# A change to a kernel

A Trainium2 kernel in raw Bass. Each change is traced through the code before it is run; then its result is given, and at the end why.

## The inputs

From the reference program:

~~~python
kernel_name = 'mk_conv_attn_hybrid_d2_conv_nhwc384_0b9d5f'
~~~

The reference program's inputs, by name, type and shape:

~~~text
x: float32 [8, 32, 32, 384]
L0_conv_qkv_w: float32 [384, 1152]
L0_conv_qkv_b: float32 [1152]
L0_conv_proj_w: float32 [384, 384]
L0_conv_proj_b: float32 [384]
L0_conv_rel_pos_h: float32 [63, 64]
L0_conv_rel_pos_w: float32 [63, 64]
L1_attn_Wq: float32 [384, 384]
L1_attn_Wk: float32 [384, 384]
L1_attn_Wv: float32 [384, 384]
L1_attn_Wo: float32 [384, 384]
L1_attn_bo: float32 [384]
L1_ffn_c_fc_1: float32 [1536, 32]
L1_ffn_c_fc_2: float32 [1, 12]
L1_ffn_c_proj_1: float32 [32, 1536]
L1_ffn_c_proj_2: float32 [12, 1]
~~~

## The kernel

This version passes the check below. Parts that the changes do not touch are left out, as marked.

~~~python
from contextlib import ExitStack
import concourse.bass as bass
from concourse import mybir
F32 = mybir.dt.float32
F16 = mybir.dt.float16
BF16 = mybir.dt.bfloat16
ALU = mybir.AluOpType
ACT = mybir.ActivationFunctionType
AX = mybir.AxisListType
P = 128
IMG = 32
T = IMG * IMG
NT = T // P
C = 384
NC_ = C // P
NH = 6
HD = 64
NPAIR = NH // 2
BANK = 512
# ... lines 20 to 23 left out
FA, FB = 32, 12
# ... lines 25 to 28 left out
RING = 4
# ... lines 30 to 49 left out
def allocate(nc, ctx, m):
    def sb(name, shape, dt):
        return ctx.enter_context(nc.sbuf_tensor(name, shape, dt))
# ... lines 53 to 60 left out
    m.bo = [sb(f"bo{n}", [P, C], F32) for n in range(2)]
    m.rel_hi = sb("rel_hi", [P, 2, NREL], F16)
    m.rel_lo = sb("rel_lo", [P, 2, NREL], F16)
# ... lines 64 to 80 left out
    m.qa = sb("qa", [P, NH, T], F16)
    m.qb = sb("qb", [P, NH, T], F16)
# ... lines 83 to 86 left out
    m.p32 = sb("p32", [P, RING, 2, BANK], F32)
# ... lines 88 to 99 left out
    m.ps = ctx.enter_context(nc.psum_tensor("ps", [P, 8, BANK], F32))
class Stage:
    def __init__(self, nc, ctx, name, sems):
        self.nc, self.ctx, self.name = nc, ctx, name
        self.sems = [ctx.enter_context(nc.semaphore(f"{name}_{s}")) for s in sems]
# ... lines 105 to 109 left out
def constants(nc, ctx, m, d, stored):
# ... lines 111 to 119 left out
    for i, w in enumerate((d.wq, d.wk, d.wv)):
        pieces.append((w.rearrange("(k p) n -> p k n", p=P), m.wqkv_hi[1][:, :, i * C:(i + 1) * C], m.wqkv_lo[1][:, :, i * C:(i + 1) * C]))
# ... lines 122 to 130 left out
    st = Stage(nc, ctx, "const", ["tables_in", "biases_in", "bias_hi", "hi_done", "lo_done", "filled", "shaped", "rel_mm", "rel_out", "rel_hi", "c1_mm",
                                  "c1_out", "c1_hi", "cp_mm", "cp_out"])
    with st as (block, tables_in, biases_in, bias_hi, hi_done, lo_done, filled, shaped, rel_mm, rel_out, rel_hi, c1_mm, c1_out, c1_hi, cp_mm, cp_out):
        @block.sync
        def _(sp):
# ... lines 136 to 140 left out
            for i, (src, _, _) in enumerate(pieces):
                if i >= NS:
                    sp.wait_ge(lo_done, i - NS + 1)
                sp.dma_start(stage[i % NS], src).then_inc(loads[i % NS], 16)
        @block.scalar
        def _(act):
            act.dma_start(m.bqk[:, :], d.qkv_b[0:2 * C].rearrange("(m p) -> p m", p=P), allow_slow_non_contiguous=True).then_inc(biases_in, 16)
            for dst, src in ((m.bv, d.qkv_b[2 * C:3 * C]), (m.bo[0], d.proj_b), (m.bo[1], d.bo),
                             (m.cf2, d.c_fc_2.rearrange("a b -> (a b)")), (m.cp2, d.c_proj_2.rearrange("a b -> (a b)"))):
                act.dma_start(dst[:, :], src.partition_broadcast(P)).then_inc(biases_in, 16)
            act.dma_start(m.xin[:, :, :], d.x_tiles[0]).then_inc(biases_in, 16)
            for i, (_, hi, _) in enumerate(pieces):
                act.wait_ge(loads[i % NS], 16 * (i // NS + 1))
                nc.scalar.activation(hi, stage[i % NS], ACT.Copy).then_inc(hi_done, 1)
            act.wait_ge(cp_mm, NF)
            nc.scalar.activation(m.cp[:, :, :], m.ps[:, 4, 0:NF * FA].rearrange("p (a b) -> p a b", a=NF), ACT.Copy).then_inc(cp_out, 1)
            act.wait_ge(c1_mm, NF)
            nc.scalar.activation(c1f, m.ps[0:FA, 1:4, :].rearrange("p a b -> p (a b)"), ACT.Copy).then_inc(c1_out, 1)
            act.wait_ge(biases_in, 16 * 7)
        @block.vector
        def _(dve):
            for i, (_, hi, lo) in enumerate(pieces):
                dve.wait_ge(hi_done, i + 1)
                nc.vector.tensor_tensor(lo, stage[i % NS], hi, ALU.subtract).then_inc(lo_done, 1)
            dve.wait_ge(rel_mm, 2)
            nc.vector.tensor_scalar(relf, m.ps[:, 0, 0:2 * NREL].rearrange("p (a b) -> p a b", a=2), 1.0 / SCALE, None, ALU.mult).then_inc(rel_out, 1)
            dve.wait_ge(rel_out, 1)
            nc.vector.tensor_copy(m.rel_hi[:, :, :], relf).then_inc(rel_hi, 1)
            dve.wait_ge(rel_hi, 1)
            nc.vector.tensor_tensor(m.rel_lo[:, :, :], relf, m.rel_hi[:, :, :], ALU.subtract)
# ... lines 171 to 174 left out
            nc.vector.tensor_tensor(m.c1[2 * FA:3 * FA, :], c1f, m.c1[0:FA, :], ALU.subtract)
# ... lines 176 to 178 left out
            nc.vector.tensor_copy(m.bv16[IMG:IMG + 1, :], m.bv[IMG:IMG + 1, :]).then_inc(bias_hi, 1)
            dve.wait_ge(bias_hi, 1)
            nc.vector.tensor_tensor(m.bv16[IMG:IMG + 1, :], m.bv[IMG:IMG + 1, :], m.bv16[IMG:IMG + 1, :], ALU.subtract)
            nc.vector.tensor_tensor(m.spread[:, :].rearrange("p (a b) -> p a b", b=FB), m.spread[:, :].rearrange("p (a b) -> p a b", b=FB),
                                    m.cp2[:, :].unsqueeze(1).broadcast_to([P, FA, FB]), ALU.mult)
        @block.gpsimd
        def _(pool):
# ... lines 186 to 190 left out
            def carve(ap, op, fill_value, base, pattern, mult):
                nc.gpsimd.affine_select(out=ap, in_=ap, compare_op=op, fill=fill_value, base=base, pattern=pattern,
                                        channel_multiplier=mult).then_inc(filled, 1)
# ... lines 194 to 209 left out
            for k in range(NC_):
                gk = m.group[:, k, :].rearrange("p (g r) -> p g r", r=GC)
                carve(gk, ALU.is_ge, 0.0, k * P, [[-GC, C // GC], [0, GC]], 1)
            for k in range(NC_):
                gk = m.group[:, k, :].rearrange("p (g r) -> p g r", r=GC)
                carve(gk, ALU.is_ge, 0.0, GC - 1 - k * P, [[GC, C // GC], [0, GC]], -1)
            for base_h in (HD, 0):
                s = slice(0, NPAIR) if base_h == HD else slice(NPAIR, NH)
                kh = m.ka0[base_h:base_h + IMG, s, :].rearrange("p s (a b) -> p s a b", a=IMG)
                kw = m.ka0[base_h + IMG:base_h + 2 * IMG, s, :].rearrange("p s (a b) -> p s a b", a=IMG)
                carve(kh, ALU.not_equal, 1.0, 0, [[0, NPAIR], [-1, IMG], [0, IMG]], 1)
                carve(kw, ALU.not_equal, 1.0, 0, [[0, NPAIR], [0, IMG], [-1, IMG]], 1)
# ... lines 222 to 226 left out
        def _(pe):
            pe.wait_ge(shaped, 1)
            pe.wait_ge(tables_in, 16 * 6)
            for i in range(2):
                nc.tensor.matmul(m.ps[:, 0, i * NREL:(i + 1) * NREL], rel2[:, 2 * i:2 * i + 2, :].rearrange("p a b -> p (a b)"), anti,
                                 start=True, stop=True).then_inc(rel_mm, 1)
# ... lines 233 to 236 left out
def semaphores(nc, ctx, prefix, names):
    return {n: ctx.enter_context(nc.semaphore(f"{prefix}_{n}")) for n in names.split()}
# ... lines 239 to 242 left out
class Norm:
    def __init__(self, nc, ctx, m, name):
        self.nc, self.m = nc, m
        self.s = semaphores(nc, ctx, name, "transposed copied stats agg mean_mm mean_out dev dev2 var_mm var_eps rstd shift normed hi lo")
        self.mean_g, self.dev, self.tvar, self.veps, self.rstd, self.shift = (m.small[:, i, 0:NC_] for i in range(6))
        self.temp = [buf[:, NC_ - 1, :].bitcast(F32) for buf in (m.hT, m.lT)]
# ... lines 249 to 251 left out
    def transposes(self, pe, n, bank):
        c, hf = n // 2, n % 2
        for t in range(4 * hf, 4 * hf + 4):
            mm = self.nc.tensor.transpose(self.m.ps[:, bank, (t % 4) * P:(t % 4 + 1) * P], self.m.xin[:, t, c * P:(c + 1) * P], self.m.ident[:, :])
        return mm
    def copy(self, act, n, bank):
        self.nc.scalar.activation(self.unit(n), tiles(self.m.ps[:, bank, :]), ACT.Copy).then_inc(self.s["copied"], 1)
# ... lines 259 to 263 left out
    def average(self, pe, bank, value):
        for i in range(NC_):
            for k in range(NC_):
                mm = self.nc.tensor.matmul(self.m.ps[:, bank, i:i + 1], self.m.group[:, k, i * P:(i + 1) * P], value(k),
                                           start=(k == 0), stop=(k == NC_ - 1))
        return mm
# ... lines 270 to 274 left out
    def deviations(self, dve):
        nc, s, m = self.nc, self.s, self.m
        nc.vector.tensor_tensor(self.dev, m.gmv[:, :, 0], self.mean_g, ALU.subtract).then_inc(s["dev"], 1)
        dve.wait_ge(s["dev"], 1)
        nc.vector.tensor_tensor(self.tvar, self.dev, self.dev, ALU.mult).then_inc(s["dev"], 1)
        dve.wait_ge(s["dev"], 2)
        nc.vector.tensor_tensor(self.tvar, self.tvar, m.gmv[:, :, 1], ALU.add).then_inc(s["dev2"], 1)
# ... lines 282 to 284 left out
    def eps(self, dve, bank):
        return self.nc.vector.tensor_scalar(self.veps, self.m.ps[:, bank, 0:NC_], 1e-5, None, ALU.add)
    def root(self, pool):
        self.nc.gpsimd.tensor_tensor(self.rstd, self.veps, self.m.minus_half[:, 0:NC_], ALU.pow).then_inc(self.s["rstd"], 1)
    def shifts(self, dve):
        dve.wait_ge(self.s["rstd"], 1)
        self.nc.vector.scalar_tensor_tensor(self.shift, self.mean_g, -1.0, self.rstd, ALU.mult, ALU.mult).then_inc(self.s["shift"], 1)
    def normalise(self, act, n):
# ... lines 293 to 295 left out
        if n >= 2:
            act.wait_ge(s["lo"], n - 1)
        self.nc.scalar.activation(tiles(self.temp[n % 2]), self.unit(n), ACT.Identity, scale=self.rstd[:, c:c + 1],
                                  bias=self.shift[:, c:c + 1]).then_inc(s["normed"], 1)
    def high(self, act, n):
        c, hf = n // 2, n % 2
        act.wait_ge(self.s["normed"], n + 1)
        self.nc.scalar.activation(self.m.xin_hi(c, 4 * hf, 4 * hf + 4), tiles(self.temp[n % 2]), ACT.Copy).then_inc(self.s["hi"], 1)
    def low(self, pool, n):
        c, hf = n // 2, n % 2
        half = slice(4 * hf, 4 * hf + 4)
        pool.wait_ge(self.s["hi"], n + 1)
        self.nc.gpsimd.tensor_tensor(self.m.xin_lo(c, 4 * hf, 4 * hf + 4), tiles(self.temp[n % 2]), self.m.xin_hi(c, 4 * hf, 4 * hf + 4),
                                     ALU.subtract).then_inc(self.s["lo"], 1)
def first_image(nc, ctx, m, norm, qkv):
    s = norm.s
    with nc.Block() as block:
        @block.tensor
        def _(pe):
# ... lines 315 to 318 left out
            pe.wait_ge(s["lo"], 2 * NC_)
            for i in range(2 * NPAIR):
                qkv.pair_products(pe, i)
        @block.scalar
        def _(act):
# ... lines 324 to 329 left out
            for i in range(2 * NPAIR):
                qkv.pair_high(act, i)
        @block.vector
        def _(dve):
# ... lines 334 to 346 left out
            for i in range(2 * NPAIR):
                qkv.pair_low(dve, i)
        @block.gpsimd
        def _(pool):
            pool.wait_ge(s["var_eps"], 1)
            norm.root(pool)
            for n in range(2 * NC_):
                norm.low(pool, n)
# ... lines 355 to 361 stand in the diff
        self.bank = (6, 4, 2, 4, 2, 4) if layer == 0 else (0, 2, 4, 6, 0, 2)
        self.before = (0, 0, 0, 4, 6, 8) if layer == 0 else (0, 0, 0, 0, 2, 4)
    def high(self, k, t0, t1):
        return self.m.xin_hi(k, t0, t1) if self.layer == 0 else self.m.hT[:, k, t0 * P:t1 * P]
    def low(self, k, t0, t1):
        return self.m.xin_lo(k, t0, t1) if self.layer == 0 else self.m.lT[:, k, t0 * P:t1 * P]
    def out2(self, i):
        return flat(self.m.ps[:, self.bank[i]:self.bank[i] + 2, :])
    def pair_products(self, pe, i, input_ready=None, part=(0, 2 * 3 * NC_)):
        nc, m, s = self.nc, self.m, self.s
        if self.before[i] and part[0] == 0:
            pe.wait_ge(s["lo"], self.before[i])
# ... lines 374 to 378 left out
        for n, j in order[part[0]:part[1]]:
# ... lines 380 to 382 left out
            mm = nc.tensor.matmul(m.ps[:, self.bank[i] + j, :], w[:, k, i * P:(i + 1) * P], x(k, 4 * j, 4 * j + 4),
                                  start=(n == 0), stop=(n == len(steps) - 1))
        if part[1] == len(order):
            mm.then_inc(s["mm"], 1)
# ... lines 387 to 390 left out
    def pair_high(self, act, i, heads=(0, 1)):
        nc, m, s = self.nc, self.m, self.s
        act.wait_ge(s["mm"], i + 1)
        for e in heads:
            h = 2 * (i % NPAIR) + e
            dst = m.qa if i < NPAIR else self.ka
            if self.layer == 0:
                nc.scalar.activation(dst[own(h), slot(h), :], self.out2(i)[own(h), :], ACT.Identity, bias=m.bqk[own(h), i:i + 1]).then_inc(s["hi"], 1)
            else:
                nc.scalar.activation(dst[own(h), slot(h), :], self.out2(i)[own(h), :], ACT.Copy).then_inc(s["hi"], 1)
    def pair_low(self, dve, i, heads=(0, 1)):
        nc, m, s, layer = self.nc, self.m, self.s, self.layer
        for e in heads:
            h = 2 * (i % NPAIR) + e
            is_q = i < NPAIR
            src = m.qa if is_q else self.ka
            if layer == 0:
                dst = m.qb[own(h), slot(h), :] if is_q else m.kc[own(h), slot(h), :]
            else:
                dst = m.qa[other(h), slot(h), :] if is_q else m.kc[own(h), slot(h), :]
            dve.wait_ge(s["hi"], 2 * i + e + 1)
            if layer == 0:
                last = nc.vector.scalar_tensor_tensor(dst, self.out2(i)[own(h), :], m.bqk[own(h), i:i + 1], src[own(h), slot(h), :],
                                                      ALU.add, ALU.subtract)
            else:
                last = nc.vector.tensor_tensor(dst, self.out2(i)[own(h), :], src[own(h), slot(h), :], ALU.subtract)
            if is_q:
                last = nc.vector.tensor_copy(m.qc[own(h), slot(h), :], src[own(h), slot(h), :])
            elif layer == 1:
                last = nc.vector.tensor_copy(self.ka[other(h), slot(h), :], src[own(h), slot(h), :])
            last.then_inc(s["lo"], 1)
    def rel_base(self, parity, axis):
        return (HD if parity == 0 else 0) + IMG * axis
# ... lines 424 to 430 stand in the diff
                for parity in range(2):
                    rows = own(parity)
                    b = self.rel_base(parity, axis)
                    o = m.ps[b:b + IMG, n % 4, i * NPAIR * IMG:(i + 1) * NPAIR * IMG].rearrange("p (s w) -> p s w", s=NPAIR)
                    sl = slice(parity * NPAIR, (parity + 1) * NPAIR)
                    def queries(buf):
                        full = buf[rows, sl, :].rearrange("p s (h w) -> p s h w", h=IMG)
                        return full[:, :, pos, :] if axis == 0 else full[:, :, :, pos]
                    t0 = IMG - 1 - pos
                    steps = ((m.rel_hi, m.qa), (m.rel_hi, m.qb), (m.rel_lo, m.qa))
                    for k, (r, q) in enumerate(steps):
                        mm = nc.tensor.matmul(o, r[rows, axis, t0:t0 + IMG], queries(q), start=(k == 0), stop=(k == len(steps) - 1))
        mm.then_inc(s["rel_mm"], 1)
    def rel_views(self, r, buf):
        m, n = self.m, r // 4
        parity, axis = r // 2 % 2, r % 2
        b = self.rel_base(parity, axis)
        src = m.ps[b:b + IMG, n % 4, 0:4 * NPAIR * IMG].rearrange("p (i s w) -> p s i w", i=4, s=NPAIR)
        full = buf[b:b + IMG, parity * NPAIR:(parity + 1) * NPAIR, :].rearrange("p s (h w) -> p s h w", h=IMG)
        if axis == 0:
# ... lines 451 to 466 stand in the diff
            pe.wait_ge(s["lo"], 8)
        if t >= 2:
            pe.wait_ge(s["v32"], t - 1)
        steps = [(x, w, k) for k in range(NC_) for x, w in ((self.high, self.wh), (self.high, self.wl), (self.low, self.wh))]
        for n, (x, w, k) in enumerate(steps):
            mm = nc.tensor.matmul(m.ps[:, 6 + t % 2, 0:C], flat_tile(x(k, t, t + 1)), w[:, k, 2 * C:3 * C],
                                  start=(n == 0), stop=(self.layer == 1 and n == len(steps) - 1))
        if self.layer == 0:
            mm = nc.tensor.matmul(m.ps[:, 6 + t % 2, 0:C], m.ones16[:, :], m.bv16[:, :], start=False, stop=True)
        mm.then_inc(s["v_mm"], 1)
    def v_high(self, act, t):
        nc, m, s = self.nc, self.m, self.s
        act.wait_ge(s["v_mm"], t + 1)
        nc.scalar.activation(m.v[:, t, :, 0:HD], m.ps[:, 6 + t % 2, 0:C].rearrange("p (h d) -> p h d", d=HD), ACT.Copy)
        nc.scalar.activation(m.o[:, t, :], m.ps[:, 6 + t % 2, 0:C], ACT.Copy).then_inc(s["v32"], 1)
    def v_low(self, pool, t):
        pool.wait_ge(self.s["v32"], t + 1)
        self.nc.gpsimd.tensor_tensor(self.m.v[:, t, :, HD + 1:VW], self.m.o[:, t, :].rearrange("p (h d) -> p h d", d=HD), self.m.v[:, t, :, 0:HD],
                                     ALU.subtract).then_inc(self.s["v_lo"], 1)
def flat_tile(ap):
    return ap if len(ap.shape) == 2 else ap.rearrange("p t q -> p (t q)")
class Attention:
    def __init__(self, nc, ctx, m, layer, proj, norm=None, next_in=None):
        self.nc, self.m, self.layer, self.proj, self.norm_, self.next_in = nc, m, layer, proj, norm, next_in
        self.s = semaphores(nc, ctx, f"attn{layer}", "scores exp hi_act hi_pool pl_dve pl_pool pv use free reduced combined nm row recip out ot_hi")
        self.ka = m.ka0 if layer == 0 else m.qb
        self.causal = layer == 1
        if self.causal:
            self.groups = [(hf, kt, max(hf * BANK, kt * P)) for hf in range(2) for kt in range(0, 4 * (hf + 1), 2)]
            self.tiles = [(qt, kh, min(BANK, (qt + 1) * P - kh * BANK)) for qt in range(NT) for kh in range(2) if (qt + 1) * P > kh * BANK]
            self.both = slice(4, NT)
        else:
            self.groups = [(hf, kt, hf * BANK) for hf in range(2) for kt in range(0, NT, 2)]
            self.tiles = [(qt, kh, BANK) for qt in range(NT) for kh in range(2)]
            self.both = slice(0, NT)
        G = self.NG = len(self.groups)
        self.NTL = len(self.tiles)
        self.N = NH * G
        self.last_of_half = {g for g in range(G) if g == G - 1 or self.groups[g + 1][0] != self.groups[g][0]}
        self.prologue = [("max", 0, n) for n in range(self.NTL)]
        steps = [[] for _ in range(self.N)]
        steps[0].append(("row", 0))
        for h in range(1, NH):
            begin, end = max(0, (h - 1) * G - ROW_LEAD), h * G - ROW_LEAD
            if h > 1:
                steps[begin].append(("row", h - 1))
            for n in range(self.NTL):
                steps[begin + n * (end - begin) // self.NTL].append(("max", h, n))
        steps[(NH - 1) * G - ROW_LEAD].append(("row", NH - 1))
        for c in range(NC_ - 1):
            for hf in range(2):
                steps[(2 * c + 2) * G + LAG + 1 + hf].append(("ot", c, hf))
        self.norm_at = {}
        if norm is not None:
            for n in range(2 * NC_):
                steps[NORM_STEPS[0] + 2 * n].append(("unit", n))
            steps[NORM_STEPS[1]].append(("mean",))
            steps[NORM_STEPS[1] + 2].append(("variance",))
            self.norm_at = {NORM_STEPS[2] + 2 * n: n for n in range(2 * NC_)}
        for st in steps:
            st.sort(key=lambda u: (u != ("row", 0), u[0] != "max"))
        self.uses_at = steps
        self.tail = [("ot", NC_ - 1, hf) for hf in range(2)]
        self.index = {}
        for u in self.prologue + [u for st in steps for u in st] + self.tail:
            self.index[u] = len(self.index)
        assert steps[0][0] == ("row", 0)
# ... lines 534 to 539 left out
    def cols(self, i):
        hf, _, q0 = self.groups[i % self.NG]
# ... lines 542 to 548 left out
    def use(self, pe, u):
# ... lines 550 to 553 left out
        if u[0] == "max":
            _, h, n = u
# ... lines 556 to 560 left out
            mm = nc.tensor.matmul(m.ps[:, bank, 0:w], m.qa[:, sl, qt * P:(qt + 1) * P], self.ka[:, sl, kh * BANK:kh * BANK + w],
                                  start=not diag, stop=True, skip_group_check=True)
        elif u[0] == "row":
            _, h = u
            pe.wait_ge(s["nm"], h + 1)
            mm = nc.tensor.transpose(m.ps[0:NT, bank, 0:P // 2].bitcast(F16), m.nm[:, h % 2, :], m.ident16[:, :])
        elif u[0] == "unit":
            if u[1] == 0:
                pe.wait_ge(self.next_in, 16)
            mm = self.norm_.transposes(pe, u[1], bank)
        elif u[0] == "mean":
            mm = self.norm_.means(pe, bank)
        elif u[0] == "variance":
            mm = self.norm_.variances(pe, bank)
        else:
            _, c, hf = u
            pe.wait_ge(s["out"], 4 * c + 3 + hf)
            for t in range(4 * hf, 4 * hf + 4):
                mm = nc.tensor.transpose(m.ps[:, bank, (t % 4) * P:(t % 4 + 1) * P], m.o[:, t, c * P:(c + 1) * P], m.ident[:, :])
        mm.then_inc(s["use"], 1)
    def score_tiles(self, pe, i):
# ... lines 582 to 588 left out
        q = slice(q0, q0 + w)
        outs = [m.ps[:, 2 * (i % 2) + j, 0:w] for j in range(2)]
        keys = [slice((kt0 + j) * P, (kt0 + j + 1) * P) for j in range(2)]
        for j in range(2):
            nc.tensor.matmul(outs[j], self.ka[:, sl, keys[j]], m.qa[:, sl, q], start=True, stop=False)
            if self.layer == 0:
                nc.tensor.matmul(outs[j], self.ka[:, sl, keys[j]], m.qb[:, sl, q], start=False, stop=False)
# ... lines 596 to 600 left out
        for j in range(2):
            mm = nc.tensor.matmul(outs[j], m.kc[crows(h), sl, keys[j]], m.qc[crows(h), sl, q], start=False, stop=True)
        mm.then_inc(s["scores"], 1)
    def weighted_values(self, pe, i):
# ... lines 605 to 609 left out
        if i == 0:
            pe.wait_ge(self.proj.s["v_lo"], NT)
# ... lines 612 to 616 left out
        for j in range(2):
            kt = kt0 + j
            for qt in range(q0 // P, 4 * (hf + 1)):
# ... lines 620 to 623 left out
                hi_p = m.ph[:, i % RING, j, e0:e0 + P]
                lo_p = m.pl[:, i % RING, j, e0:e0 + P]
                work += [(c0, HD + 1, hi_p, m.v[:, kt, h, 0:HD + 1]), (c0, HD, hi_p, m.v[:, kt, h, HD + 1:VW]),
                         (c0, HD + 1, lo_p, m.v[:, kt, h, 0:HD + 1])]
        for n, (c0, w, e, v) in enumerate(work):
            mm = nc.tensor.matmul(m.ps[:, 6 + half % 2, c0:c0 + w], e, v, start=(first and n == 0),
                                  stop=(g in self.last_of_half and n == len(work) - 1), skip_group_check=True)
        mm.then_inc(s["pv"], 1)
# ... lines 632 to 652 left out
    def high_part(self, eng, i, copy, sem):
        m, w = self.m, self.cols(i)
        eng.wait_ge(self.s["exp"], i + 1)
        if i >= RING:
            eng.wait_ge(self.s["pv"], i - RING + 1)
        copy(m.ph[:, i % RING, :, 0:w], m.p32[:, i % RING, :, 0:w]).then_inc(sem, 1)
    def ot_high(self, act, u):
        _, c, hf = u
        act.wait_ge(self.s["use"], self.index[u] + 1)
        self.nc.scalar.activation(self.m.hT[:, c, hf * BANK:(hf + 1) * BANK], self.m.ps[:, self.bank(u), :], ACT.Copy).then_inc(self.s["ot_hi"], 1)
    def scalar(self, act):
        nc, m, s = self.nc, self.m, self.s
        for i in range(self.N):
            w = self.cols(i)
            act.wait_ge(s["scores"], i + 1)
            if i >= RING:
                self.wait_lo(act, i - RING)
            nc.scalar.activation(m.p32[:, i % RING, :, 0:w], m.ps[:, 2 * (i % 2):2 * (i % 2) + 2, 0:w], ACT.Exp, scale=SCALE).then_inc(s["exp"], 1)
            if self.even(i):
                self.high_part(act, i, lambda out, in_: nc.scalar.activation(out, in_, ACT.Copy), s["hi_act"])
# ... lines 673 to 681 left out
        if self.norm_at:
            act.wait_ge(self.norm_.s["lo"], 2 * NC_)
        for u in self.tail:
            self.ot_high(act, u)
    def release(self, dve, u):
        nc, m, s, r = self.nc, self.m, self.s, self.index[u]
        bank = self.bank(u)
        if u[0] == "max":
            _, h, n = u
# ... lines 691 to 695 left out
        elif u[0] == "row":
            _, h = u
# ... lines 698 to 717 left out
        else:
            _, c, hf = u
            dve.wait_ge(s["ot_hi"], 2 * c + hf + 1)
            half = slice(hf * BANK, (hf + 1) * BANK)
            nc.vector.tensor_tensor(m.lT[:, c, half], m.ps[:, bank, :], m.hT[:, c, half], ALU.subtract).then_inc(s["free"], 1)
    def combine(self, dve, h):
        nc, m, s, both = self.nc, self.m, self.s, self.both
# ... lines 725 to 727 left out
        nc.vector.tensor_scalar(m.nm[:, h % 2, :], m.mxp[:, h % 2, 0, :], -1.0 / MSCALE, None, ALU.mult).then_inc(s["nm"], 1)
    def low_part(self, eng, engine, i, sem):
        m, w = self.m, self.cols(i)
        self.wait_hi(eng, i)
        if i >= RING:
            eng.wait_ge(self.s["pv"], i - RING + 1)
        engine.tensor_tensor(m.pl[:, i % RING, :, 0:w], m.p32[:, i % RING, :, 0:w], m.ph[:, i % RING, :, 0:w], ALU.subtract).then_inc(sem, 1)
    def normalise(self, dve, i):
# ... lines 736 to 741 left out
        if half == 0:
            dve.wait_ge(self.proj.s["v_lo"], NT)
        nc.vector.reciprocal(m.rs[:, half % 2, :], acc[:, :, HD]).then_inc(s["recip"], 1)
        dve.wait_ge(s["recip"], half + 1)
        nc.vector.tensor_tensor(m.o[:, hf * 4:(hf + 1) * 4, h * HD:(h + 1) * HD], acc[:, :, 0:HD],
                                m.rs[:, half % 2, :].unsqueeze(2).broadcast_to([P, 4, HD]), ALU.mult).then_inc(s["out"], 1)
    def vector(self, dve):
        for i in range(self.N + LAG):
# ... lines 750 to 752 left out
            if 1 <= i <= self.N and not self.even(i - 1):
                self.low_part(dve, self.nc.vector, i - 1, self.s["pl_dve"])
            for u in late:
                self.release(dve, u)
            if i >= LAG and (i - LAG) % self.NG in self.last_of_half:
                self.normalise(dve, i - LAG)
# ... lines 759 to 767 stand in the diff
                self.high_part(pool, i, lambda out, in_: nc.gpsimd.tensor_scalar(out, in_, 1.0, 0.0, ALU.mult, ALU.add), self.s["hi_pool"])
            if ("variance",) in self.uses_at[i]:
                pool.wait_ge(self.s["free"], self.index[("variance",)] + 1)
                self.norm_.root(pool)
            if i in self.norm_at:
                self.norm_.low(pool, self.norm_at[i])
    def row_in(self, sp, h):
        m = self.m
        sp.wait_ge(self.s["free"], self.index[("row", h)] + 1)
        sp.dma_start(m.qc[mrow(h):mrow(h) + 1, slot(h), :].rearrange("p (a b) -> p a b", a=NT), m.rowt[:, :]).then_inc(self.s["row"], 16)
    def outputs_ready(self, eng, c, hf):
# ... lines 779 to 791 stand in the diff
        if channels[0] == 0:
            a.outputs_ready(pe, 1, t // 4)
            if t < 4:
                pe.wait_ge(a.s["exp"], a.N if t >= 2 else a.N - 1)
            elif t < 6:
                pe.wait_ge(a.s["out"], 2 * NH)
# ... lines 798 to 801 left out
        for n, (x, w, k) in enumerate(steps):
            mm = nc.tensor.matmul(m.ps[:, self.BANKS[t], 0:C], x[:, k, t * P:(t + 1) * P], w[:, k, :],
                                  start=(channels[0] == 0 and n == 0), stop=(channels[-1] == NC_ - 1 and n == len(steps) - 1))
        if channels[-1] == NC_ - 1:
            mm.then_inc(self.s["mm"], 1)
    def between(self, pe):
        def work(step):
            for t in BETWEEN.get(step, ()):
                self.products(pe, t, range(NC_ - 1))
        return work
    def rest(self, pe):
        for t in range(NT):
            self.products(pe, t, [NC_ - 1] if t < 4 else range(NC_))
# ... lines 815 to 821 stand in the diff
        dve.wait_ge(self.s["added"], t + 1)
        self.nc.vector.bn_stats(self.m.stats[:, t, :], self.m.x[:, t, :]).then_inc(self.s["stats"], 1)
    def aggregate(self, dve, t):
        dve.wait_ge(self.s["stats"], t + 1)
        self.nc.vector.bn_aggr(self.m.mv[:, t, :], self.m.stats[:, t, :]).then_inc(self.s["mv"], 1)
    def eps(self, dve, hf):
        dve.wait_ge(self.s["mv"], 4 * (hf + 1))
        t = slice(4 * hf, 4 * hf + 4)
        self.nc.vector.tensor_scalar(self.m.ln[:, 0, t], self.m.mv[:, t, 1], 1e-5, None, ALU.add).then_inc(self.s["eps"], 1)
    def root(self, pool, hf):
        t = slice(4 * hf, 4 * hf + 4)
        pool.wait_ge(self.s["eps"], hf + 1)
        self.nc.gpsimd.tensor_tensor(self.m.ln[:, 1, t], self.m.ln[:, 0, t], self.m.minus_half[:, t], ALU.pow).then_inc(self.s["rstd"], 1)
    def shift(self, dve, hf):
        t = slice(4 * hf, 4 * hf + 4)
        dve.wait_ge(self.s["rstd"], hf + 1)
        self.nc.vector.scalar_tensor_tensor(self.m.ln[:, 2, t], self.m.mv[:, t, 0], -1.0, self.m.ln[:, 1, t], ALU.mult, ALU.mult).then_inc(self.s["shift"], 1)
    def norm(self, act, t, dst):
        act.wait_ge(self.s["shift"], t // 4 + 1)
        self.nc.scalar.activation(dst[:, t, :], self.m.x[:, t, :], ACT.Identity, scale=self.m.ln[:, 1, t:t + 1],
                                  bias=self.m.ln[:, 2, t:t + 1]).then_inc(self.s["normed"], 1)
    def vector(self, dve):
        for t in range(NT):
            self.add(dve, t)
# ... lines 846 to 855 left out
    def gpsimd(self, pool):
        for hf in range(2):
            self.root(pool, hf)
class LayerNorm:
    BANKS = ((4, 5, 2), (3, 6, 7))
    def __init__(self, nc, ctx, m, proj):
        self.nc, self.m, self.proj = nc, m, proj
        self.s = semaphores(nc, ctx, "ln", "transposed hi lo")
    def tensor(self, pe, hf):
        m = self.m
        for c in range(NC_):
            if hf == 0 and c == 2:
                pe.wait_ge(self.proj.s["added"], 3)
            for t in range(4 * hf, 4 * hf + 4):
                pe.wait_ge(self.proj.s["normed"], t + 1)
                mm = self.nc.tensor.transpose(m.ps[:, self.BANKS[hf][c], (t % 4) * P:(t % 4 + 1) * P], m.o[:, t, c * P:(c + 1) * P], m.ident[:, :])
            mm.then_inc(self.s["transposed"], 1)
    def high(self, act, hf, c):
        act.wait_ge(self.s["transposed"], 3 * hf + c + 1)
        self.nc.scalar.activation(self.m.hT[:, c, hf * BANK:(hf + 1) * BANK], self.m.ps[:, self.BANKS[hf][c], :], ACT.Copy).then_inc(self.s["hi"], 1)
# ... lines 876 to 884 left out
    def low(self, dve, hf, c):
        half = slice(hf * BANK, (hf + 1) * BANK)
        dve.wait_ge(self.s["hi"], 3 * hf + c + 1)
        self.nc.vector.tensor_tensor(self.m.lT[:, c, half], self.m.ps[:, self.BANKS[hf][c], :], self.m.hT[:, c, half], ALU.subtract).then_inc(self.s["lo"], 1)
# ... lines 889 to 892 left out
    def ready(self, pe, j, k):
        pe.wait_ge(self.s["lo"], 3 * j + k + 1)
class FeedForward:
    NHID = RING
    PAIRS = NF // 2
    BANKS = (6, 6, 6, 6, 0, 1, 0, 1)
    def __init__(self, nc, ctx, m, proj):
        self.nc, self.m, self.proj = nc, m, proj
        self.s = semaphores(nc, ctx, "ff", "scaled x2 x2_t x2_hi x2_lo up act down each o2 spread added")
        self.y = m.o
        self.x2 = m.ph[:, 0, 0, :].bitcast(F32).rearrange("p (t a) -> p t a", t=NT)
        self.stack = flat(m.ph[0:3 * FA, 1, :, :])
        self.o2 = flat(m.pl[:, 0:2, :, :].rearrange("p r a b -> p r (a b)")).bitcast(F32)
    def scale(self, pool, t):
        pool.wait_ge(self.proj.s["normed"], t + 1)
        y3 = self.y[:, t, :].rearrange("p (a b) -> p a b", b=FB)
        self.nc.gpsimd.tensor_tensor(y3, y3, self.m.cf2[:, :].unsqueeze(1).broadcast_to([P, FA, FB]), ALU.mult).then_inc(self.s["scaled"], 1)
# ... lines 910 to 912 left out
    def x2_transposes(self, pe, hf):
        for t in range(4 * hf, 4 * hf + 4):
            pe.wait_ge(self.s["x2"], t + 1)
            mm = self.nc.tensor.transpose(self.m.ps[0:FA, hf, (t % 4) * P:(t % 4 + 1) * P], self.x2[:, t, :], self.m.ident[:, :])
        mm.then_inc(self.s["x2_t"], 1)
    def x2_high(self, act, hf):
        half = slice(hf * BANK, (hf + 1) * BANK)
        act.wait_ge(self.s["x2_t"], hf + 1)
        for r in (0, 2):
            self.nc.scalar.activation(self.stack[r * FA:(r + 1) * FA, half], self.m.ps[0:FA, hf, :], ACT.Copy).then_inc(self.s["x2_hi"], 1)
    def x2_low(self, dve, hf):
        half = slice(hf * BANK, (hf + 1) * BANK)
        dve.wait_ge(self.s["x2_hi"], 2 * (hf + 1))
        self.nc.vector.tensor_tensor(self.stack[FA:2 * FA, half], self.m.ps[0:FA, hf, :], self.stack[0:FA, half], ALU.subtract).then_inc(self.s["x2_lo"], 1)
    def up(self, pe, i):
# ... lines 928 to 933 left out
        for j in range(2):
            mm = self.nc.tensor.matmul(m.ps[:, j, :], m.c1[:, (f + j) * P:(f + j + 1) * P], self.stack[:, hf * BANK:(hf + 1) * BANK],
                                       start=True, stop=True)
        mm.then_inc(s["up"], 1)
    def gelu(self, act, i):
# ... lines 939 to 941 left out
        self.nc.scalar.activation(self.m.p32[:, i % self.NHID, :, :], self.m.ps[:, 0:2, :], ACT.Gelu).then_inc(self.s["act"], 1)
    def down(self, pe, i):
# ... lines 944 to 946 left out
        for j in range(2):
            q = (f + j) % 4
            mm = self.nc.tensor.matmul(m.ps[q * FA:(q + 1) * FA, 6 + hf, :], m.cp[:, f + j, :], m.p32[:, i % self.NHID, j, :],
                                       start=(f + j < 4), stop=(f + j >= NF - 4), skip_group_check=True)
        mm.then_inc(s["each"], 1)
# ... lines 952 to 954 left out
    def spread(self, pe, t):
# ... lines 956 to 963 left out
        self.nc.tensor.matmul(self.m.ps[:, self.BANKS[t], 0:C], self.o2[:, t * P:(t + 1) * P], self.m.spread[:, :], start=True, stop=True).then_inc(self.s["spread"], 1)
    def add(self, dve, t):
        dve.wait_ge(self.s["spread"], t + 1)
        self.nc.vector.tensor_tensor(self.m.x[:, t, :], self.m.ps[:, self.BANKS[t], 0:C], self.m.x[:, t, :], ALU.add).then_inc(self.s["added"], 1)
    def store(self, sp, out_ap, stored):
        for hf in range(2):
            t = slice(4 * hf, 4 * hf + 4)
# ... lines 971 to 974 left out
def build(nc, x, qkv_w, qkv_b, proj_w, proj_b, rel_h, rel_w, wq, wk, wv, wo, bo, c_fc_1, c_fc_2, c_proj_1, c_proj_2, out):
    d = Dram()
    d.qkv_w, d.qkv_b, d.proj_w, d.proj_b, d.rel_h, d.rel_w = qkv_w, qkv_b, proj_w, proj_b, rel_h, rel_w
    d.wq, d.wk, d.wv, d.wo, d.bo = wq, wk, wv, wo, bo
# ... lines 979 to 982 left out
    with ExitStack() as ctx:
        m = Mem()
        allocate(nc, ctx, m)
        stored = ctx.enter_context(nc.semaphore("stored"))
        constants(nc, ctx, m, d, stored)
        first_image(nc, ctx, m, Norm(nc, ctx, m, "gn_first"), Projections(nc, ctx, m, 0, "qkv_first"))
        first = ctx.enter_context(nc.semaphore("loop_first"))
        x_in = ctx.enter_context(nc.semaphore("x_in"))
        next_in = ctx.enter_context(nc.semaphore("next_in"))
# ... lines 992 to 1005 stand in the diff
        FILL = (0, 4, 6, 6, 6, 6, 7, 7, 6, 6, 0, 0)
        HIGHS = (0, 1, 4, 5, 7, 8, 10, 11)
        SPREADS = (7, 8, 9, 10)
        with nc.Fori(0, images) as b:
# ... lines 1010 to 1021 stand in the diff
                    proj0.rest(pe)
                    ln.tensor(pe, 0)
                    qkv1.pair_products(pe, 0, ln.ready, (0, EACH // 2))
                    ln.tensor(pe, 1)
                    qkv1.pair_products(pe, 1, ln.ready, (0, EACH // 2))
                    for i in range(2):
# ... lines 1028 to 1030 left out
                    for t in range(NT - 1):
                        qkv1.v_products(pe, t)
                        for n in range(t * attn1.NTL // (NT - 1), (t + 1) * attn1.NTL // (NT - 1)):
                            attn1.use(pe, attn1.prologue[n])
                    pe.wait_ge(qkv1.s["lo"], 2 * PAIRS)
                    attn1.tensor(pe, proj1.between(pe), lambda: qkv1.v_products(pe, NT - 1))
                    proj1.rest(pe)
                    pe.wait_ge(norm.s["lo"], 2 * NC_)
                    pe.wait_ge(proj1.s["added"], 6)
                    for i in range(3):
                        qkv0.pair_products(pe, i)
                    pe.wait_ge(proj1.s["added"], NT)
                    ff.x2_transposes(pe, 0)
                    ff.x2_transposes(pe, 1)
                    for i in range(2 * ff.PAIRS + 1):
                        if i < 2 * ff.PAIRS:
                            ff.up(pe, i)
                        if i == 1:
                            pe.wait_ge(qkv0.s["lo"], 2)
                        if i >= 1:
                            ff.down(pe, i - 1)
                        if i < 2 * ff.PAIRS and FILL[i]:
                            qkv0.fill(pe, 3 * EACH + sum(FILL[:i]), 3 * EACH + sum(FILL[:i + 1]))
                        if i in SPREADS:
                            ff.spread(pe, SPREADS.index(i))
                    for t in range(4, NT):
# ... lines 1057 to 1062 stand in the diff
                            for r in range(4 * n, 4 * n + 4):
                                qkv0.rel_high(act, r)
                    attn0.scalar(act)
                    ln.scalar(act)
                    for i in range(PAIRS):
                        qkv1.pair_high(act, i)
                    for t in range(NT):
                        qkv1.v_high(act, t)
                    attn1.scalar(act)
                    for t in range(4):
                        proj1.norm(act, t, ff.y)
                    qkv0.pair_high(act, 0)
                    for t in range(4, NT):
                        proj1.norm(act, t, ff.y)
                    qkv0.pair_high(act, 1)
                    ff.x2_high(act, 0)
                    ff.x2_high(act, 1)
                    for i in range(2 * ff.PAIRS):
                        ff.gelu(act, i)
                        if i in HIGHS:
                            n = HIGHS.index(i)
# ... lines 1084 to 1091 stand in the diff
                    proj0.vector(dve)
                    ln.vector(dve)
                    for i in range(PAIRS):
                        qkv1.pair_low(dve, i)
                    for t in range(NT):
                        for n in range(t * attn1.NTL // NT, (t + 1) * attn1.NTL // NT):
                            attn1.release(dve, attn1.prologue[n])
                    attn1.vector(dve)
                    proj1.vector(dve)
                    for t in range(NT):
                        if t == 2:
                            qkv0.pair_low(dve, 0)
                        ff.reduce(dve, t)
                    qkv0.pair_low(dve, 1, (0,))
                    ff.x2_low(dve, 0)
                    ff.x2_low(dve, 1)
                    qkv0.pair_low(dve, 1, (1,))
                    for i in range(2, 4):
                        qkv0.pair_low(dve, i)
                    ff.o2_out(dve, 0)
                    for t in range(4):
                        ff.add(dve, t)
                        if t in (1, 2):
                            qkv0.pair_low(dve, 4, (t - 1,))
                    qkv0.pair_low(dve, 5, (0,))
                    ff.o2_out(dve, 1)
                    ff.add(dve, 4)
                    ff.add(dve, 5)
                    qkv0.pair_low(dve, 5, (1,))
                    ff.add(dve, 6)
# ... lines 1122 to 1138 stand in the diff
                        if t == 1:
                            proj1.root(pool, 1)
                @block.sync
                def _(sp):
                    sp.wait_ge(stored, (b + 1) * STORES)
                    sp.dma_start(m.x[:, :, :], d.x_tiles[b]).then_inc(x_in, 16)
                    attn0.row_in(sp, 0)
                    sp.wait_ge(qkv0.s["v_mm"], NT)
                    sp.dma_start(m.xin[:, :, :], d.x_tiles[(b + 1) % images]).then_inc(next_in, 16)
                    for h in range(1, NH):
                        attn0.row_in(sp, h)
                    for h in range(NH):
                        attn1.row_in(sp, h)
# ... lines 1152 to 1154 left out
        with nc.Block() as block:
            @block.sync
            def _(sp):
# ... lines 1158 to 1175 left out
~~~

## The check

Each version is built for the chip and then run in the instruction-level simulator with its race detector on. The run must end, and the outputs must be finite and agree with the reference within bounds. A version can fail by a data race, a semaphore race, a deadlock, NaN or inf, wrong values, a read of memory that it has not written, or a refusal by the build. The simulator fills memory that was never written with NaN and refuses most reads of bytes that still belong to an earlier tile.

## Change 1, to the kernel above

~~~diff
--- before.py
+++ after.py
@@ -355,7 +355,7 @@
 class Projections:
     def __init__(self, nc, ctx, m, layer, name):
         self.nc, self.m, self.layer = nc, m, layer
-        self.s = semaphores(nc, ctx, name, "mm hi lo rel_mm rel_hi rel_lo v_mm v32 v_lo" if layer == 0
+        self.s = semaphores(nc, ctx, name, "mm hi lo rel_mm rel_hi rel_lo rel_out rel_hi_pool rel_lo_pool v_mm v32 v_lo" if layer == 0
                             else "mm hi lo v_mm v32 v_lo")
         self.wh, self.wl = m.wqkv_hi[layer], m.wqkv_lo[layer]
         self.ka = m.ka0 if layer == 0 else m.qb
@@ -424,7 +424,8 @@
     def rel_products(self, pe, n):
         nc, m, s = self.nc, self.m, self.s
         if n >= 4:
-            pe.wait_ge(s["rel_lo"], 4 * (n - 3))
+            pe.wait_ge(s["rel_lo"], 3 * (n - 3))
+            pe.wait_ge(s["rel_out"], n - 3)
         for i in range(4):
             pos = 4 * n + i
             for axis in range(2):
@@ -451,16 +452,33 @@
             return src, full[:, :, 4 * n:4 * n + 4, :]
         return src, full[:, :, :, 4 * n:4 * n + 4].rearrange("p s h i -> p s i h")
     def rel_high(self, act, r):
-        act.wait_ge(self.s["rel_mm"], r // 4 + 1)
-        if r >= 4:
-            act.wait_ge(self.s["rel_lo"], r - 3)
+        s, n = self.s, r // 4
+        if r % 4 == 0:
+            act.wait_ge(s["rel_mm"], n + 1)
         src, dst = self.rel_views(r, self.m.qa)
-        self.nc.scalar.activation(dst, src, ACT.Copy).then_inc(self.s["rel_hi"], 1)
+        if r % 4 < 3:
+            self.nc.scalar.activation(dst, src, ACT.Copy).then_inc(s["rel_hi"], 1)
+            return
+        if n >= RING:
+            act.wait_ge(s["rel_lo_pool"], n - RING + 1)
+        self.nc.scalar.activation(self.rel_stage(n), src, ACT.Copy).then_inc(s["rel_out"], 1)
+    def rel_stage(self, n):
+        b = self.rel_base(1, 1)
+        return self.m.p32[b:b + IMG, n % RING, 0, 0:4 * NPAIR * IMG].rearrange("p (s i w) -> p s i w", s=NPAIR, i=4)
     def rel_low(self, dve, r):
-        dve.wait_ge(self.s["rel_hi"], r + 1)
+        dve.wait_ge(self.s["rel_hi"], 3 * (r // 4) + r % 4 + 1)
         src, hi = self.rel_views(r, self.m.qa)
         _, lo = self.rel_views(r, self.m.qb)
         self.nc.vector.tensor_tensor(lo, src, hi, ALU.subtract).then_inc(self.s["rel_lo"], 1)
+    def rel_split(self, pool, n):
+        s = self.s
+        _, hi = self.rel_views(4 * n + 3, self.m.qa)
+        _, lo = self.rel_views(4 * n + 3, self.m.qb)
+        pool.wait_ge(s["rel_out"], n + 1)
+        self.nc.gpsimd.tensor_scalar(hi, self.rel_stage(n), 1.0, 0.0, ALU.mult, ALU.add).then_inc(s["rel_hi_pool"], 1)
+        pool.wait_ge(s["rel_hi_pool"], n + 1)
+        self.nc.gpsimd.tensor_tensor(lo, self.rel_stage(n), hi, ALU.subtract).then_inc(s["rel_lo_pool"], 1)
+        pool.wait_ge(s["rel_lo_pool"], n + 1)
     def v_products(self, pe, t):
         nc, m, s = self.nc, self.m, self.s
         if t == 0 and self.layer == 1:
@@ -759,9 +777,11 @@
             if i == self.N + LAG - 2:
                 self.release(dve, self.tail[0])
         self.release(dve, self.tail[1])
-    def gpsimd(self, pool):
+    def gpsimd(self, pool, beside):
         nc = self.nc
         for i in range(self.N):
+            if beside:
+                beside(pool, i)
             if self.even(i):
                 self.low_part(pool, nc.gpsimd, i, self.s["pl_pool"])
             else:
@@ -779,13 +799,18 @@
         eng.wait_ge(self.s["free"], self.index[("ot", c, hf)] + 1)
 class OutProjection:
     BANKS = (0, 1, 2, 3, 6, 7, 0, 1)
-    def __init__(self, nc, ctx, m, layer, attn):
-        self.nc, self.m, self.layer, self.attn = nc, m, layer, attn
+    def __init__(self, nc, ctx, m, layer, attn, x_in=None):
+        self.nc, self.m, self.layer, self.attn, self.x_in = nc, m, layer, attn, x_in
         self.s = semaphores(nc, ctx, f"proj{layer}", "biased mm added stats mv eps rstd shift normed")
-    def bias(self, pool):
+    def bias(self, pool, t):
         m = self.m
-        self.nc.gpsimd.tensor_tensor(m.x[:, :, :], m.x[:, :, :], m.bo[self.layer][:, :].unsqueeze(1).broadcast_to([P, NT, C]),
-                                     ALU.add).then_inc(self.s["biased"], 1)
+        self.nc.gpsimd.tensor_tensor(m.x[:, t, :], m.x[:, t, :], m.bo[self.layer][:, :].unsqueeze(1).broadcast_to([P, t.stop - t.start, C]),
+                                     ALU.add).then_inc(self.s["biased"], t.stop - t.start)
+    def bias_tiles(self, pool, i):
+        if i == 3:
+            pool.wait_ge(self.x_in, 16)
+        if i % 4 == 3 and i // 4 < NT:
+            self.bias(pool, slice(i // 4, i // 4 + 1))
     def products(self, pe, t, channels):
         nc, m, a = self.nc, self.m, self.attn
         steps = [(x, w, k) for k in channels for x, w in ((m.hT, m.wo_hi[self.layer]), (m.hT, m.wo_lo[self.layer]), (m.lT, m.wo_hi[self.layer]))]
@@ -815,7 +840,7 @@
     def add(self, dve, t):
         nc, m, s = self.nc, self.m, self.s
         if t == 0:
-            dve.wait_ge(s["biased"], 1)
+            dve.wait_ge(s["biased"], NT)
         dve.wait_ge(s["mm"], t + 1)
         nc.vector.tensor_tensor(m.x[:, t, :], m.ps[:, self.BANKS[t], 0:C], m.x[:, t, :], ALU.add).then_inc(s["added"], 1)
     def statistics(self, dve, t):
@@ -992,14 +1017,15 @@
         norm = Norm(nc, ctx, m, "gn")
         qkv0 = Projections(nc, ctx, m, 0, "qkv0")
         attn0 = Attention(nc, ctx, m, 0, qkv0, norm, next_in)
-        proj0 = OutProjection(nc, ctx, m, 0, attn0)
+        proj0 = OutProjection(nc, ctx, m, 0, attn0, x_in)
         ln = LayerNorm(nc, ctx, m, proj0)
         qkv1 = Projections(nc, ctx, m, 1, "qkv1")
         attn1 = Attention(nc, ctx, m, 1, qkv1)
         proj1 = OutProjection(nc, ctx, m, 1, attn1)
         ff = FeedForward(nc, ctx, m, proj1)
         last = ctx.enter_context(nc.semaphore("loop_last"))
-        WITH_V = ((0,), (1,), (2, 3), (4, 5), (6, 7), (), (), ())
+        FIRST = (0,)
+        WITH_V = ((1,), (2,), (3, 4), (5, 6), (7,), (), (), ())
         RELS = IMG
         PAIRS = 2 * NPAIR
         EACH = 6 * NC_
@@ -1010,12 +1036,15 @@
             with nc.Block() as block:
                 @block.tensor
                 def _(pe):
+                    for n in FIRST:
+                        qkv0.rel_products(pe, n)
                     for t in range(NT - 1):
                         qkv0.v_products(pe, t)
                         for n in WITH_V[t]:
                             qkv0.rel_products(pe, n)
                         if t == 5:
-                            pe.wait_ge(qkv0.s["rel_lo"], RELS)
+                            pe.wait_ge(qkv0.s["rel_lo"], 3 * RELS // 4)
+                            pe.wait_ge(qkv0.s["rel_lo_pool"], RELS // 4)
                         for u in attn0.prologue[slice(0, 6) if t == 5 else slice(6, None) if t == 6 else slice(0, 0)]:
                             attn0.use(pe, u)
                     attn0.tensor(pe, proj0.between(pe), lambda: qkv0.v_products(pe, NT - 1))
@@ -1057,6 +1086,8 @@
                         ff.spread(pe, t)
                 @block.scalar
                 def _(act):
+                    for r in range(4 * len(FIRST)):
+                        qkv0.rel_high(act, r)
                     for t in range(NT):
                         qkv0.v_high(act, t)
                         for n in WITH_V[t]:
@@ -1084,8 +1115,9 @@
                             qkv0.pair_high(act, 2 + n // 2, (n % 2,))
                 @block.vector
                 def _(dve):
-                    for n in range(RELS):
-                        qkv0.rel_low(dve, n)
+                    for r in range(RELS):
+                        if r % 4 < 3:
+                            qkv0.rel_low(dve, r)
                     for u in attn0.prologue:
                         attn0.release(dve, u)
                     attn0.vector(dve)
@@ -1122,17 +1154,20 @@
                     ff.add(dve, 7)
                 @block.gpsimd
                 def _(pool):
-                    pool.wait_ge(x_in, 16)
-                    proj0.bias(pool)
+                    for n in FIRST:
+                        qkv0.rel_split(pool, n)
                     for t in range(NT):
                         qkv0.v_low(pool, t)
-                    attn0.gpsimd(pool)
+                        pool.wait_ge(qkv0.s["v_lo"], t + 1)
+                        for n in WITH_V[t]:
+                            qkv0.rel_split(pool, n)
+                    attn0.gpsimd(pool, proj0.bias_tiles)
                     proj0.gpsimd(pool)
                     pool.wait_ge(proj0.s["normed"], NT)
-                    proj1.bias(pool)
+                    proj1.bias(pool, slice(0, NT))
                     for t in range(NT):
                         qkv1.v_low(pool, t)
-                    attn1.gpsimd(pool)
+                    attn1.gpsimd(pool, None)
                     proj1.root(pool, 0)
                     for t in range(NT):
                         ff.scale(pool, t)
~~~

### Trace

1. The hunks, in order.
 - `Projections.__init__`: adds semaphores `rel_out`, `rel_hi_pool`, `rel_lo_pool` for layer 0.
 - `rel_products`: the bank-reuse wait becomes `rel_lo >= 3*(n-3)` plus `rel_out >= n-3` (PSUM banks 0-3).
 - `rel_high`, `rel_stage`, `rel_low`, `rel_split`: quarter `r%4==3` goes PSUM → `p32` on ScalarE, then GpSimd makes hi (`qa`) and lo (`qb`).
 - `Attention.gpsimd`: gains `beside`.
 - `OutProjection`: `bias` takes a tile slice, and `bias_tiles` waits `x_in` at i=3.
 - `add`: waits `biased >= NT`.
 - Setup: `FIRST=(0,)`, and `WITH_V` is shifted.
 - PE, ACT, DVE and Pool bodies: group 0 moves first, the waits before the prologue are split in two, `v_low` gains a wait, and the bias moves into attention.

2. Semaphores. Three more names on each of `qkv_first` and `qkv0` make six. The printed lists hold roughly 150 names, against 256 in hardware. The name `const_rel_out` has another prefix, so nothing is shared. `rel_hi` and `rel_out` are raised by ACT only, `rel_lo` by DVE only, and the two pool ones by Pool only. No wait can be met by a mixture of increments from different engines.

3. Which quadrants does each quarter use? `rel_base` gives r%4=0: 64, 1: 96, 2: 0, 3: 32. The staged quarter is therefore partitions 32-63, slots 3-5. PE reads queries at `own(1)`, partitions 64-127 of those slots, and partitions 0-63 of slots 0-2. Pool's new writes to `qa[32:64,3:6]` and `qb[32:64,3:6]` touch none of those bytes.

4. Shapes. `rel_stage` takes 0:384 of a 512-column row as [32,3,4,32]. `src` from "p (i s w) -> p s i w" is [32,3,4,32], and `hi` and `lo` on axis 1, "p s i h", are [32,3,4,32]. Three free dims were already used by the old `rel_low`. Pool's two instructions have the forms of `high_part` and `low_part`, all operands being SBUF. Pool never touches PSUM, as the Trainium skill requires. All start at partition 32.

5. The wait `rel_lo >= r - 3` is removed from `rel_high`. Did it protect anything? ACT reads bank n%4 and writes pixels of group n, each written once. The bank holds group n because of `act.wait_ge(s["rel_mm"], n + 1)` at r%4==0, which precedes the other three in the same queue. ACT and DVE may read one bank together, but ACT is then on a later quarter than DVE. The Trainium skill's PSUM page says a different quadrant of the same bank does not collide. A later group lies in another bank until PE refills it.
 Could ACT get four groups ahead, onto the same quadrant DVE is reading? That needs `rel_mm` for n+4, which PE issues only after `rel_lo >= 3*(n+1)`; DVE is then done with group n.

6. Bank refill, n=4: `rel_lo >= 3` means DVE finished r=0,1,2, each behind its `rel_hi`; `rel_out >= 1` means ACT read r=3. Middle, n=5: 6 and 2. Last, n=7: 12 and 4, groups 0-3. Every reader of the bank is covered.

7. `rel_low` counts: r=0 waits 1, r=2 waits 3, r=4 waits 4, r=30 waits 3*7+2+1=24. ACT raises `rel_hi` 24 times in that order, so each value names the right copy.

8. Staging slots. n=0..3 fill slots 0..3; n=4 waits `rel_lo_pool >= 1`, n=7 waits 4. Split n-4 raises it on the subtract, which itself follows `pool.wait_ge(s["rel_hi_pool"], n + 1)`. Both Pool reads of the slot are therefore finished. That same wait orders the Pool read of `hi` after its write.

9. Who else owns `p32`? FeedForward's `gelu` and `down` use it at the end of an iteration. The new write comes at the start of the next one's Block. The start already relies on that Block boundary: `v_products(0)` writes bank 6 with no wait, and FF used bank 6 last. At the other end, exp 0 writes slot 0 over stage 4. Chain: exp waits `scores`, PE issues scores after `pe.wait_ge(qkv0.s["rel_lo_pool"], RELS // 4)`, which is 8 and means every split ended. The overwrite is ordered.

10. Is group 0 ahead of `v_products(0)` too early? It reads `qa` and `qb` finished in the previous Block, and writes bank 0. Before the change it followed `v_products(0)`, which adds no printed wait for layer 0 at t=0. Nothing it depended on is lost.

11. Deadlock trace. Groups: 0; then 1, 2, 3+4, 5+6, 7 with t=0..4, eight in all. ACT at n=4 (after `v_high(2)`) needs split 0, Pool's first. n=5 needs split 1, after `v_low(0)`; n=6 needs split 2, after `v_low(1)`; n=7, after `v_high(4)`, needs split 3, after `v_low(2)`. PE at t=5 needs split 7, which follows `v_low(4)` and so `v_mm` 5, already issued. DVE needs only `rel_hi`, 24 in total, and `3*32//4` is 24. Every wait points to earlier work.

12. Prologue matmuls may reuse banks 0-3 (the bank map is left out). After `rel_lo` 24 and `rel_lo_pool` 8, all DVE and ACT reads of the relative banks are over, and all `qa` and `qb` rows are written.

13. `pool.wait_ge(qkv0.s["v_lo"], t + 1)` waits on Pool's own increment from the preceding `v_low(t)`, so it is always satisfied.

14. Bias. Layer 0: G=8, N=48. i=3,7,...,31 give tiles 0..7, each adding 1 to `biased`. `bias_tiles` waits `x_in` at i=3, before the first access, and later tiles follow on the same queue. SP loads x first in its stream, after `stored`, so Pool cannot stall there for its own later work. `add` waits 8 before touching x.

15. Layer 1 calls `bias(pool, slice(0, NT))`, one instruction with `.then_inc(..., 8)`. Is 8 legal on a compute engine? The Trainium skill's overview says compute semaphores increment by 1. Whether the builder rejects a larger constant is not shown by any printed line. The value itself is right: 8 meets `biased >= NT`, and each `OutProjection` has its own semaphore. This remains a residual doubt about the build.

16. `attn1.gpsimd(pool, None)` skips `beside`. The semaphore reset at the loop's end is left out, so whether it names the new semaphores cannot be read.

17. Weighing. The riskiest new access is the stage in `p32`. `act.wait_ge(s["rel_lo_pool"], n - RING + 1)` and PE's wait for 8 close it on both sides. Counts, quadrants and queue orders agree. What is left is the increment of 8, a possible refusal with no printed check behind it. The forecast is a pass.

Verdict before the run: it passes the check (chance of passing: 84 in 100).

### Result

The version passed the check.

## Why change 1 passed

A near version failed with a data race:

~~~text
RaceCondition: Serialization hazard (Pool instruction with Q7 core 0 reading SBUF partitions 32-47 then Pool instruction with Q7 core 2 reading SBUF partitions 32-47): the earlier instruction is Pool instruction #57 and engine Pool is only synchronized with Pool instructions through #56 when the current instruction issues; two Q7 cores both reading, or both writing, the same 16 SBUF partitions at the same time can corrupt data and hang the Pool engine (seen on trn2 hardware). Make the Pool engine wait for the earlier instruction's completion before it issues the current one.
Earlier instruction:
[cut]
~~~

From that version to this one:

~~~diff
--- before.py
+++ after.py
@@ -479,4 +479,5 @@
         pool.wait_ge(s["rel_hi_pool"], n + 1)
         self.nc.gpsimd.tensor_tensor(lo, self.rel_stage(n), hi, ALU.subtract).then_inc(s["rel_lo_pool"], 1)
+        pool.wait_ge(s["rel_lo_pool"], n + 1)
     def v_products(self, pe, t):
         nc, m, s = self.nc, self.m, self.s
@@ -1158,4 +1159,5 @@
                     for t in range(NT):
                         qkv0.v_low(pool, t)
+                        pool.wait_ge(qkv0.s["v_lo"], t + 1)
                         for n in WITH_V[t]:
                             qkv0.rel_split(pool, n)
~~~

The easiest place to break is Pool's queue, where instructions starting at partition 32 now alternate with `v_low`, whose operands start at 0. Counting cores from the operand's start, `rel_split` has core 0 on partitions 32-47 and `v_low` has core 2 there.

The message states the rule: two Q7 cores must not both read, or both write, the same 16 partitions at the same time. The Trainium skill's GPSIMD page adds that consecutive Pool instructions are no barrier between cores, so queue order does not separate them.

The near run names core 0 on 32-47 first, then core 2. That fits the subtract in `rel_split` followed by `v_low`, likely split 0 and `v_low(0)`; the printed part does not name them. The added `pool.wait_ge(s["rel_lo_pool"], n + 1)` holds Pool until that subtract completes.

The opposite order, `v_low(t)` then a split, is closed by `pool.wait_ge(qkv0.s["v_lo"], t + 1)`. No run of a version lacking only that line is shown. Inside a split both instructions start at 32, so the core map does not change. The layer 0 bias and attention operands printed start at 0, like `v_low`.

On a chip. No chip run of this version is shown, and a pass in the simulator leaves that open.

The trace in hindsight. The outcome was reached without the decisive reason: no step compares core maps for starts 0 and 32, and the wait after the subtract is never examined.

Step 13 is false: the `v_lo` wait is called "always satisfied". It blocks Pool until `v_low(t)` completes, which separates core 2 from the split's core 0 on partitions 32-47. It is sure to be met in the end, not already met at issue.

The other counts hold on recount: `rel_lo` 24, `rel_lo_pool` 8, `biased` 8, N=48, bias at i=3 to 31.

Step 15's doubt is settled for the build and simulator: the increment of 8 was accepted. Steps 12 and 16 rest on left-out lines, and step 3 takes `own` as partition halves without its definition.

To carry over. When Pool work with operands starting at partition 32 is placed between Pool work starting at 0, work out which core serves each 16 partitions in both, and look for a wait on the earlier instruction's completion at each switch, in both directions.
